# A change to a kernel

A Trainium2 kernel in raw Bass. Each change is traced through the code before it is run; then its result is given, and at the end why.

## The inputs

From the reference program:

~~~python
kernel_name = 'mk_xattn_ffn_d2_seqx_r4_33d37f'
~~~

The reference program's inputs, by name, type and shape:

~~~text
x: float32 [8, 256, 256]
ctx_1024: float32 [8, 256, 256]
L0_xattn_ln1_w: float32 [256]
L0_xattn_ln1_b: float32 [256]
L0_xattn_ln2_w: float32 [256]
L0_xattn_ln2_b: float32 [256]
L0_xattn_Wq: float32 [256, 1024]
L0_xattn_Wkv: float32 [256, 2048]
L0_xattn_Wo: float32 [1024, 256]
L0_ffn_w_router: float32 [16, 256]
L0_ffn_gate_up_proj: float32 [16, 256, 1024]
L0_ffn_down_proj: float32 [16, 512, 256]
L0_ffn_w_gate: float32 [512, 256]
L0_ffn_w_up: float32 [512, 256]
L0_ffn_w_down: float32 [256, 512]
L1_xattn_Wq: float32 [256, 256]
L1_xattn_bq: float32 [256]
L1_xattn_Wk: float32 [256, 256]
L1_xattn_bk: float32 [256]
L1_xattn_Wv: float32 [256, 256]
L1_xattn_bv: float32 [256]
L1_xattn_Wo: float32 [256, 256]
L1_xattn_bo: float32 [256]
L1_ffn_gate_w: float32 [8, 256]
L1_ffn_w_gate: float32 [8, 1024, 256]
L1_ffn_w_up: float32 [8, 1024, 256]
L1_ffn_w_down: float32 [8, 256, 1024]
~~~

## The kernel

This version passes the check below. Parts that the changes do not touch are left out, as marked.

~~~python
import math
from contextlib import ExitStack
import concourse.bass as bass
from concourse import mybir
F32 = mybir.dt.float32
F32R = mybir.dt.float32r
BF16 = mybir.dt.bfloat16
I32 = mybir.dt.int32
U32 = mybir.dt.uint32
ALU = mybir.AluOpType
ACT = mybir.ActivationFunctionType
AX = mybir.AxisListType
P = 128
# ... lines 14 to 18 left out
        self.eng, self.sem, self.n = eng, sem, 0
# ... lines 20 to 26 left out
def wait(eng, sem, value):
    if not isinstance(value, int) or value > 0:
        eng.wait_ge(sem, value)
# ... lines 30 to 42 left out
def attend_latents(nc, g, io):
    NB, S, D, KC = g.NB, g.S, g.D, g.KC
    N = 2 * S
    NC = N // P
    DH = 64
    PAIRS, GROUPS = 8, 4
    INNER = PAIRS * P
    QSCALE = 1.0 / DH ** 0.5
    with ExitStack() as ctx:
        def sb(name, shape, dt=F32):
            return ctx.enter_context(nc.sbuf_tensor(name, shape, dt))
        def psum(name, shape):
            return ctx.enter_context(nc.psum_tensor(name, shape, F32))
        def sem(name):
            return ctx.enter_context(nc.semaphore(name))
        ctx_in, lat, xn = sb("a_ctx_in", [P, 2, D]), sb("a_lat", [P, 2, D]), sb("a_xn", [P, 4, D])
        stats, mv, rstd = sb("a_stats", [P, 6, 6]), sb("a_mv", [P, 6, 2]), sb("a_rstd", [P, 6])
        var, tmp, guess = sb("a_var", [P, 4]), sb("a_tmp", [P, 4]), sb("a_guess", [P, 4], I32)
        affine, zeros = sb("a_affine", [P, 4, KC]), sb("a_zeros", [P, D])
        full = sb("a_full", [P, KC, N])
        kvT_h = [sb(f"a_kvT_h{i}", [P, KC, N], F32R) for i in range(2)]
        kvT_l = [sb(f"a_kvT_l{i}", [P, KC, N], F32R) for i in range(2)]
        PIECES, OUT_PIECES = GROUPS, 2
# ... lines 66 to 86 stand in the diff
        normed, inputs_turned, filled = sem("a_normed"), sem("a_inputs_turned"), sem("a_filled")
# ... lines 88 to 94 stand in the diff
        y_done, added = sem("a_y_done"), sem("a_added")
        x_dram = io["x"].rearrange("b (h p) d -> p b h d", p=P)
        c_dram = io["ctx_1024"].rearrange("b (h p) d -> p b h d", p=P)
        def after(b, r, bp, last):
            if r < PAIRS - 1:
                return b, r + 1, bp
            return None if last == 2 else (b + 1, 0, 1 - bp)
        def before(b, r, first):
# ... lines 103 to 108 stand in the diff
                def load(b):
                    wait(sp, loaded, 32 * b)
                    wait(sp, normed, b)
                    sp.dma_start(g.x[:, bass.ds(2 * b, 2), :], x_dram[:, bass.ds(b, 1)]).then_inc(loaded, 16)
                    sp.dma_start(ctx_in[:, :, :], c_dram[:, bass.ds(b, 1)]).then_inc(loaded, 16)
                def load_piece(i):
                    wait(sp, w_ready, i - 1)
                    if i < PIECES:
                        part = raw[i % 2][:, :].rearrange("p (w c n) -> p w c n", w=3, c=KC)
                        wq, wkv = io["L0_xattn_Wq"], io["L0_xattn_Wkv"]
                        for w, (src, at) in enumerate(((wq, 0), (wkv, 0), (wkv, INNER))):
                            at += 2 * P * i
                            sp.dma_start(part[:, w, :, :], src[:, at:at + 2 * P].rearrange("(c p) n -> p c n", p=P)
                                         ).then_inc(w_in[i % 2], 16)
                    else:
                        rows = slice((i - PIECES) * INNER // 2, (i - PIECES + 1) * INNER // 2)
                        sp.dma_start(raw[i % 2][:, 0:PAIRS * D // 2].rearrange("p (r n) -> p r n", r=PAIRS // 2),
                                     io["L0_xattn_Wo"][rows, :].rearrange("(r p) n -> p r n", p=P)
                                     ).then_inc(w_in[i % 2], 16)
                load(0)
                for i, name in enumerate(("L0_xattn_ln1_w", "L0_xattn_ln1_b", "L0_xattn_ln2_w", "L0_xattn_ln2_b")):
                    sp.dma_start(affine[:, i, :], io[name]).then_inc(const_in, 16)
                load_piece(0)
                load_piece(1)
# ... lines 133 to 139 stand in the diff
                    load(b)
                sp.wait_ge(stored, 16)
            @block.gpsimd
            def _(pool):
                def low_kv(b, bp, kc):
                    pool.wait_ge(kvh_set, KC * b + kc + 1)
                    pool.tensor_tensor(kvT_l[bp][:, kc, :], full[:, kc, :], kvT_h[bp][:, kc, :],
                                       ALU.subtract).then_inc(kvl_set, 1)
                def low_o(b, r):
                    pool.wait_ge(oh_set, PAIRS * b + r + 1)
                    pool.tensor_tensor(o_l[:, r, :], o_full[r % 4][:, :], o_h[:, r, :], ALU.subtract).then_inc(ol_set, 1)
                def split_piece(i):
# ... lines 152 to 156 left out
                    else:
                        full_w = raw[i % 2][:, 0:PAIRS * D // 2].rearrange("p (r n) -> p r n", r=PAIRS // 2)
                        rows = slice((i - PIECES) * PAIRS // 2, (i - PIECES + 1) * PAIRS // 2)
                        high, low = out_h[:, rows, :], out_l[:, rows, :]
                    pool.tensor_copy(high, full_w).then_inc(wh_set, 1)
                    pool.wait_ge(wh_set, i + 1)
# ... lines 163 to 180 stand in the diff
                    low_kv(0, 0, kc)
                for i in range(1, PIECES + OUT_PIECES):
                    split_piece(i)
                batches(pool, NB, step)
                for r in range(PAIRS - 2, PAIRS):
                    low_o(NB - 1, r)
            @block.tensor
            def _(pe):
                def threefold(out, pairs):
                    passes = [(s, m) for (sh, sl), (mh, ml) in pairs for s, m in ((sh, mh), (sh, ml), (sl, mh))]
                    for i, (s, m) in enumerate(passes):
                        ins = pe.matmul(out, s, m, start=(i == 0), stop=(i == len(passes) - 1))
                    return ins
                def project(out, which, r, bp, at):
# ... lines 195 to 311 stand in the diff
            def _(act):
                def high_kv(b, bp, kc):
                    act.wait_ge(filled, KC * b + kc + 1)
                    act.activation(kvT_h[bp][:, kc, :], full[:, kc, :], ACT.Copy).then_inc(kvh_set, 1)
# ... lines 316 to 343 stand in the diff
                    wait(act, o_done, s - 1)
# ... lines 345 to 355 stand in the diff
                        wait(act, y_done, b)
# ... lines 357 to 398 stand in the diff
            @block.vector
            def _(dve):
                link = Chain(dve, chain)
                PARTS = 19
                def seed_root(n):
                    link(dve.tensor_scalar(var[:, 0:n], mv[:, 0:4, 1] if n == 4 else mv[:, 4:6, 1], EPS, None, ALU.add))
                    link(dve.tensor_scalar(guess[:, 0:n], var[:, 0:n].bitcast(I32), 1, None, ALU.logical_shift_right))
                    link(dve.tensor_scalar(guess[:, 0:n], guess[:, 0:n], -1, 0x5f3759df, ALU.mult, ALU.add))
                def newton(n, src, dst, half):
                    if half == 0:
                        link(dve.tensor_tensor(tmp[:, 0:n], src, src, ALU.mult))
                        link(dve.tensor_tensor(tmp[:, 0:n], tmp[:, 0:n], var[:, 0:n], ALU.mult))
                    else:
                        link(dve.tensor_scalar(tmp[:, 0:n], tmp[:, 0:n], -0.5, 1.5, ALU.mult, ALU.add))
                        link(dve.tensor_tensor(dst, src, tmp[:, 0:n], ALU.mult))
                def prepare(b, part):
                    def rows(t):
# ... lines 416 to 450 left out
                    elif part in range(12, 18):
                        newton(2, guess[:, 0:2].bitcast(F32) if part < 14 else rstd[:, 4:6], rstd[:, 4:6], part % 2)
                    elif part == 18:
                        for t in range(2):
                            ins = dve.tensor_scalar(xn[:, 2 + t, :], lat[:, t, :], mv[:, 4 + t, 0:1],
                                                    rstd[:, 4 + t:5 + t], ALU.subtract, ALU.mult)
                        ins.then_inc(normed, 1)
                def fill(b, kc):
                    dve.wait_ge(inputs_turned, KC * b + kc + 1)
# ... lines 460 to 494 stand in the diff
                    wait(dve, ol_set, s - 3)
                    dve.tensor_copy(inverse_T[:, :], out_p[:, 1, :]).then_inc(invT_set, 1)
                    dve.wait_ge(invT_set, s + 1)
                    dve.tensor_tensor(o_full[r % 4][:, :], out_p[:, 0, :], inverse_T[:, :], ALU.mult).then_inc(o_set, 1)
# ... lines 499 to 546 stand in the diff
    def __init__(self, ctx, nc, g, name):
        def sb(what, shape, dt):
            return [ctx.enter_context(nc.sbuf_tensor(f"{name}_{what}{i}", shape, dt)) for i in range(2)]
        def sem(what):
            return ctx.enter_context(nc.semaphore(f"{name}_{what}"))
        self.g = g
        NT = g.NT
# ... lines 554 to 557 left out
        self.xn = sb("xn", [P, 2, g.D], F32)
        self.full = sb("full", [P, g.KC, g.S], F32)
        self.have_var, self.have_std, self.normed = sem("have_var"), sem("have_std"), sem("normed")
        self.turned, self.filled = sem("turned"), sem("filled")
# ... lines 562 to 572 left out
    def root(self, act):
        act.wait_ge(self.have_var, 1)
        act.activation(self.std[:, :], self.mv[:, :, 1], ACT.Sqrt, bias=self.g.eps[:, 0:1]).then_inc(self.have_std, 1)
# ... lines 576 to 582 left out
    def turn(self, pe, b, par):
        pe.wait_ge(self.normed, b + 1)
        wait(pe, self.filled, b - 1)
        for kc in range(self.g.KC):
            for t in range(2):
                ins = pe.transpose(self.ps[par][:, kc, t * P:(t + 1) * P],
                                   self.xn[par][:, t, kc * P:(kc + 1) * P], self.g.ident[:, :])
        ins.then_inc(self.turned, 1)
    def fill(self, dve, b, par):
        dve.wait_ge(self.turned, b + 1)
        dve.tensor_copy(self.full[par][:, :, :], self.ps[par][:, :, :]).then_inc(self.filled, 1)
    def take_high(self, act, b, par):
        act.wait_ge(self.filled, b + 1)
        act.activation(self.g.xT_h[:, :, bass.ds(b * self.g.S, self.g.S)], self.full[par][:, :, :],
                       ACT.Copy).then_inc(self.high, 1)
    def take_low(self, pool, b, par):
        at = bass.ds(b * self.g.S, self.g.S)
        pool.wait_ge(self.high, b + 1)
        pool.tensor_tensor(self.g.xT_l[:, :, at], self.full[par][:, :, :], self.g.xT_h[:, :, at],
                           ALU.subtract).then_inc(self.low, 1)
# ... lines 603 to 607 left out
def norm_and_route(nc, g, io):
    NB, KC, E = g.NB, g.KC, g.E
    with ExitStack() as ctx:
        def sem(name):
            return ctx.enter_context(nc.semaphore(name))
# ... lines 613 to 615 left out
        raw = [ctx.enter_context(nc.sbuf_tensor(f"c_raw{i}", w.shape, F32)) for i, w in enumerate(g.shared_h)]
        raw_in, wh_set, wl_set = [sem(f"c_raw_in{i}") for i in range(3)], sem("c_wh_set"), sem("c_wl_set")
        norm = Norm(ctx, nc, g, "c")
        with nc.Block() as block:
# ... lines 620 to 625 left out
            def _(pool):
                for i in range(3):
                    pool.wait_ge(wh_set, i + 1)
                    pool.tensor_tensor(g.shared_l[i][:, :, :], raw[i][:, :, :], g.shared_h[i][:, :, :], ALU.subtract).then_inc(wl_set, 1)
                batches(pool, NB, lambda b, par, first, last: norm.take_low(pool, b, par))
            @block.scalar
            def _(act):
                def keep(b, par):
                    act.wait_ge(norm.normed, b + 1)
                    act.activation(g.xn[:, bass.ds(2 * b, 2), :], norm.xn[par][:, :, :], ACT.Copy).then_inc(kept, 1)
                def take_logits(b, par):
                    act.wait_ge(logit_done, b + 1)
                    act.activation(g.logits[:, bass.ds(2 * b, 2), :], logit_ps[par][:, :, :],
                                   ACT.Copy).then_inc(logit_set, 1)
# ... lines 640 to 644 left out
                for i in range(3):
                    act.wait_ge(raw_in[i], 16)
                    act.activation(g.shared_h[i][:, :, :], raw[i][:, :, :], ACT.Copy).then_inc(wh_set, 1)
# ... lines 648 to 652 left out
            def _(pe):
                def route(b, par):
                    pe.wait_ge(norm.filled, b + 1)
# ... lines 656 to 683 left out
def run_mixture(nc, g, io):
    NB, S, NT, E, D, KC, F, BLOCKS = g.NB, g.S, g.NT, g.E, g.D, g.KC, g.F, g.BLOCKS
    FC = F // P
    N = 512
    TILES = N // P
    GROUPS = NT // TILES
    EARLY = 3
    AHEAD = 3
    with ExitStack() as ctx:
        def sb(name, shape, dt=F32):
            return ctx.enter_context(nc.sbuf_tensor(name, shape, dt))
        def psum(name, shape):
            return ctx.enter_context(nc.psum_tensor(name, shape, F32))
        def sem(name):
            return ctx.enter_context(nc.semaphore(name))
        top, score = sb("r_top", [P, NT]), sb("r_score", [P, NT])
        order, first = sb("r_order", [P, E]), sb("r_first", [P, NT])
# ... lines 701 to 712 left out
        rows, rowsT = [sb(f"e_rows{i}", [P, D]) for i in range(AHEAD)], [sb(f"e_rowsT{i}", [P, KC, P]) for i in range(2)]
# ... lines 714 to 719 left out
        xn = [sb(f"g_xn{i}", [P, 2, D]) for i in range(2)]
# ... lines 721 to 731 left out
        high, low, summed, added = sem("s_high"), sem("s_low"), sem("s_summed"), sem("s_added")
# ... lines 733 to 738 left out
        routed = [sem(f"g_routed{i}") for i in range(GROUPS)]
# ... lines 740 to 746 left out
        with nc.Block() as block:
            @block.sync
            def _(sp):
# ... lines 750 to 756 left out
                def load_rows(j):
                    wait(sp, rows_turned, j - AHEAD + 1)
                    sp.dma_start(rows[j % AHEAD][:, :], rows_dram[:, j, :]).then_inc(rows_in[j % AHEAD], 16)
# ... lines 760 to 775 left out
            def _(pool):
# ... lines 777 to 785 left out
                for t in range(NT):
                    pool.wait_ge(scaled, t + 1)
                    pool.indirect_dma_start(g.rows_in[:, :], bass.IndirectOffsetOnAxis(ap=g.row_of[:, t:t + 1], axis=0),
                                            g.xn[:, t, :], None).then_inc(scattered, 16)
                for n, (high_w, low_w) in enumerate(splits):
                    pool.wait_ge(wh_set, n + 1)
                    pool.tensor_tensor(low_w[:, :, :], raw[n][:, :, :], high_w[:, :, :], ALU.subtract).then_inc(wl_set, 1)
# ... lines 793 to 797 left out
                for t in range(NT):
                    if t < TILES * EARLY:
                        pool.wait_ge(added, t // TILES + 1)
# ... lines 801 to 806 left out
            def _(pe):
                def product(out, i, n, done):
                    grp, c = n // FC, n % FC
                    at = slice(grp * N, (grp + 1) * N)
# ... lines 811 to 815 left out
                    ins.then_inc(done, 1)
                def down(grp):
                    pe.wait_ge(low, FC * (grp + 1))
                    wait(pe, added, grp)
# ... lines 820 to 843 left out
                def expand(out, j, half, done):
                    for f in range(FC):
                        at = half * F + f * P
# ... lines 847 to 849 left out
                    ins.then_inc(done, 1)
# ... lines 851 to 892 left out
            def _(act):
# ... lines 894 to 908 left out
                def apply(b):
# ... lines 910 to 912 left out
                    for t in range(2):
                        i = b % 2 * 2 + t
                        ins = act.activation(xn[b % 2][:, t, :], g.x[:, 2 * b + t, :], ACT.Identity,
                                             bias=shift[grp % 2][:, i:i + 1], scale=rstd[grp % 2][:, i:i + 1])
# ... lines 917 to 953 left out
            def _(dve):
# ... lines 955 to 1018 left out
                def add(grp):
# ... lines 1020 to 1022 left out
                    for i in range(2):
                        at = slice(grp * TILES + 2 * i, grp * TILES + 2 * i + 2)
# ... lines 1025 to 1053 left out
                def low_x(b):
                    dve.wait_ge(xh_set, b + 1)
                    at = slice(b * S, (b + 1) * S)
# ... lines 1057 to 1089 left out
def attend_context(nc, g, io):
    NB, S, D, KC = g.NB, g.S, g.D, g.KC
    HEADS, DH, PAD = 16, 16, 32
    FOUR, STEPS, PER = 4, 8, P // DH
    with ExitStack() as ctx:
        def sb(name, shape, dt=F32):
            return ctx.enter_context(nc.sbuf_tensor(name, shape, dt))
        def psum(name, shape):
            return ctx.enter_context(nc.psum_tensor(name, shape, F32))
        def sem(name):
            return ctx.enter_context(nc.semaphore(name))
# ... lines 1101 to 1109 left out
        probs = [sb(f"h_probs{i}", [P, FOUR, S]) for i in range(4)]
        probsT = [sb(f"h_probsT{i}", [P, PER, 2, S]) for i in range(2)]
        v = [sb(f"h_v{i}", [P, 2, HEADS, PAD]) for i in range(2)]
        negmax, total = sb("h_negmax", [P, 4, FOUR]), sb("h_total", [P, KC, 2, PER])
        one_inverse = sb("h_one_inverse", [P, KC, 2, PER])
        inverse = [sb(f"h_inverse{i}", [P, 2, PER, DH]) for i in range(KC)]
        scale_T, o_full = sb("h_scale_T", [P, KC, S]), [sb(f"h_o{i}", [P, S]) for i in range(KC)]
        o_h, o_l = sb("h_o_h", [P, KC, S], F32R), sb("h_o_l", [P, KC, S], F32R)
        scores = [psum(f"h_scores{i}", [P, 2, 2, S]) for i in range(2)]
        turned_p = [psum(f"h_turned{i}", [P, 2, 2, P]) for i in range(2)]
        proj, out_p = psum("h_proj", [P, 2, S]), psum("h_out", [P, 2, S])
        ctx_in, zeroed, chain, mask_set = sem("h_ctx_in"), sem("h_zeroed"), sem("h_chain"), sem("h_mask_set")
        ctxh_set, ctxl_set = sem("h_ctxh_set"), sem("h_ctxl_set")
        q_done, q_set, k_done, k_set, kz_set = sem("h_q_done"), sem("h_q_set"), sem("h_k_done"), sem("h_k_set"), sem("h_kz_set")
        v_done, v_set = sem("h_v_done"), sem("h_v_set")
        scored, max_set, exp_set = sem("h_scored"), sem("h_max_set"), sem("h_exp_set")
        turned, evened = [sem(f"h_turned{i}") for i in range(2)], [sem(f"h_evened{i}") for i in range(2)]
        recip_set, inv_set = sem("h_recip_set"), sem("h_inv_set")
        o_done, scaleT_set, o_set, oh_set, ol_set = sem("h_o_done"), sem("h_scaleT_set"), sem("h_o_set"), sem("h_oh_set"), sem("h_ol_set")
        y_done, added, biased = sem("h_y_done"), sem("h_added"), sem("h_biased")
# ... lines 1130 to 1155 left out
                def low_o(b, m):
                    pool.wait_ge(oh_set, KC * b + m + 1)
                    pool.tensor_tensor(o_l[:, m, :], o_full[m][:, :], o_h[:, m, :], ALU.subtract).then_inc(ol_set, 1)
# ... lines 1159 to 1193 left out
                def set_q(b):
                    act.wait_ge(q_done, b + 1)
                    for m in range(KC):
                        ins = act.activation(q[b % 2][:, m, :], proj[:, m, :], ACT.Identity, bias=bias_q[:, m:m + 1])
                    ins.then_inc(q_set, 1)
# ... lines 1199 to 1215 left out
                def high_o(b, m):
                    act.wait_ge(o_set, KC * b + m + 1)
                    if m == 0:
                        wait(act, y_done, b)
                    act.activation(o_h[:, m, :], o_full[m][:, :], ACT.Copy).then_inc(oh_set, 1)
# ... lines 1221 to 1240 left out
                def threefold(out, stationary, moving, kcs):
                    passes = [(s, m) for kc in kcs
                              for s, m in ((stationary(kc)[0], moving(kc)[0]), (stationary(kc)[0], moving(kc)[1]),
                                           (stationary(kc)[1], moving(kc)[0]))]
                    for i, (s, m) in enumerate(passes):
                        ins = pe.matmul(out, s, m, start=(i == 0), stop=(i == len(passes) - 1))
                    return ins
                def project_k(b):
                    wait(pe, v_set, b)
                    pe.wait_ge(ctxl_set, b + 1)
                    for m in range(KC):
                        ins = threefold(proj[:, m, :],
                                        lambda kc: (w_h[WK][:, kc, m * P:(m + 1) * P], w_l[WK][:, kc, m * P:(m + 1) * P]),
                                        lambda kc: (ctx_h[b % 2][:, kc, :], ctx_l[b % 2][:, kc, :]), range(KC))
                    ins.then_inc(k_done, 1)
                def project_q(b):
                    at = slice(b * S, (b + 1) * S)
                    pe.wait_ge(k_set, b + 1)
                    for m in range(KC):
                        ins = threefold(proj[:, m, :],
                                        lambda kc: (w_h[WQ][:, kc, m * P:(m + 1) * P], w_l[WQ][:, kc, m * P:(m + 1) * P]),
                                        lambda kc: (g.xT_h[:, kc, at], g.xT_l[:, kc, at]), range(KC))
                    ins.then_inc(q_done, 1)
# ... lines 1264 to 1358 left out
                def maximum(b, s):
                    dve.wait_ge(scored, STEPS * b + s + 1)
                    dve.tensor_reduce(negmax[:, s % 4, :], scores[s % 2][:, :, :, :].rearrange("p j e k -> p (j e) k"), AX.X, ALU.max,
                                      negate=True).then_inc(max_set, 1)
# ... lines 1363 to 1370 left out
                def invert(b, m):
                    n = KC * b + m
                    dve.wait_ge(exp_set, 4 * n + 4)
                    wait(dve, inv_set, n - 1)
                    dve.reciprocal(one_inverse[:, m, :, :], total[:, m, :, :]).then_inc(recip_set, 1)
                def set_out(b, m):
                    n = KC * b + m
                    dve.wait_ge(o_done, n + 1)
                    dve.tensor_copy(scale_T[:, m, :], out_p[:, 1, :]).then_inc(scaleT_set, 1)
                    dve.wait_ge(scaleT_set, n + 1)
                    wait(dve, ol_set, n - 1)
                    dve.tensor_tensor(o_full[m][:, :], out_p[:, 0, :], scale_T[:, m, :], ALU.mult).then_inc(o_set, 1)
# ... lines 1383 to 1417 left out
def norm_and_gate(nc, g, io):
    NB, S, KC, E = g.NB, g.S, g.KC, g.E2
    with ExitStack() as ctx:
        def sem(name):
            return ctx.enter_context(nc.semaphore(name))
# ... lines 1423 to 1499 left out
def choose_and_run(nc, g, io):
    NB, S, D, KC, E, SLOTS = g.NB, g.S, g.D, g.KC, g.E2, g.SLOTS
    ROWS = NB * E
    CHUNKS = g.I // P
    N = NB * SLOTS
    TILES = N // P
    W = 2 * KC * P + D
    RAWS = 4
    with ExitStack() as ctx:
        def sb(name, shape, dt=F32):
            return ctx.enter_context(nc.sbuf_tensor(name, shape, dt))
        def psum(name, shape):
            return ctx.enter_context(nc.psum_tensor(name, shape, F32))
        def sem(name):
            return ctx.enter_context(nc.semaphore(name))
        peak, total, inverse = sb("t_peak", [P, 2 * NB]), sb("t_total", [P, 2 * NB]), sb("t_inverse", [P, 2 * NB])
# ... lines 1516 to 1524 left out
        rows = sb("n_rows", [P, TILES, D])
# ... lines 1526 to 1744 left out
    g.NB, g.S, g.D = io["x"].shape
    g.KC, g.NT = g.D // P, g.NB * g.S // P
# ... lines 1747 to 1750 left out
    g.I, g.SLOTS = chunks * P, g.S // g.E2 * 2
# ... lines 1752 to 1758 left out
        g.ident, g.eps = keep(whole, "ident", [P, P]), keep(whole, "eps", [P, 1])
# ... lines 1760 to 1826 left out
~~~

## The check

Each version is built for the chip and then run in the instruction-level simulator with its race detector on. The run must end, and the outputs must be finite and agree with the reference within bounds. A version can fail by a data race, a semaphore race, a deadlock, NaN or inf, wrong values, a read of memory that it has not written, or a refusal by the build. The simulator fills memory that was never written with NaN and refuses most reads of bytes that still belong to an earlier tile.

## Change 1, to the kernel above

~~~diff
--- before.py
+++ after.py
@@ -66,21 +66,20 @@
         raw = [sb(f"a_raw{i}", [P, 3 * KC * N // 2]) for i in range(2)]
         w_h, w_l = sb("a_w_h", [P, 3, KC, INNER], F32R), sb("a_w_l", [P, 3, KC, INNER], F32R)
         out_h, out_l = sb("a_out_h", [P, PAIRS, D], F32R), sb("a_out_l", [P, PAIRS, D], F32R)
-        k_hl = [[sb(f"a_k_hl{i}{h}", [P, N], F32R) for h in range(2)] for i in range(2)]
-        q_hh = [sb(f"a_q_hh{i}", [P, 2, S], F32R) for i in range(2)]
-        q_l = [sb(f"a_q_l{i}", [P, 2, S], F32R) for i in range(2)]
+        k_h, k_l = [sb(f"a_k_h{i}", [P, N], F32R) for i in range(2)], [sb(f"a_k_l{i}", [P, N], F32R) for i in range(2)]
+        q_h, q_l = [sb(f"a_q_h{i}", [P, S], F32R) for i in range(2)], [sb(f"a_q_l{i}", [P, S], F32R) for i in range(2)]
         halves = [slice(0, DH), slice(DH, P)]
         v = [sb(f"a_v{i}", [P, NC, 2 * P]) for i in range(2)]
         probs = [sb(f"a_p{i}", [P, N]) for i in range(4)]
         probsT = [[sb(f"a_pT{i}{h}", [P, NC, S]) for h in range(2)] for i in range(2)]
-        negmax, total, inverse = sb("a_negmax", [P, 4]), sb("a_total", [P, 2, 2, 2]), sb("a_inverse", [P, 2, 2, 2])
+        negmax, total, inverse = sb("a_negmax", [P, 2, 2]), sb("a_total", [P, 2, 2, 2]), sb("a_inverse", [P, 2, 2, 2])
         inverses = [sb(f"a_inverses{i}", [P, 2, 2, DH]) for i in range(2)]
         inverse_T, o_full = sb("a_inverse_T", [P, S]), [sb(f"a_o{i}", [P, S]) for i in range(4)]
         o_h, o_l = sb("a_o_h", [P, PAIRS, S], F32R), sb("a_o_l", [P, PAIRS, S], F32R)
-        scores = [psum(f"a_s{i}", [P, N]) for i in range(2)]
+        scores = [psum(f"a_s{i}", [P, 2, N]) for i in range(2)]
         turned_p = [psum(f"a_t{i}", [P, NC, P]) for i in range(2)]
-        out_p, k_p, v_p = psum("a_out_p", [P, 2, S]), psum("a_k_p", [P, N]), psum("a_v_p", [P, 2, 2 * P])
-        q_p = psum("a_q_p", [P, N])
+        out_p, proj = psum("a_out_p", [P, 2, S]), psum("a_proj", [P, N])
+        v_p = proj[:, :].rearrange("p (c n) -> p c n", c=2)
         loaded, const_in, zeroed, stored = sem("a_loaded"), sem("a_const_in"), sem("a_zeroed"), sem("a_stored")
         w_in = [sem(f"a_w_in{i}") for i in range(2)]
         wh_set, w_ready, ident_set, chain = sem("a_wh_set"), sem("a_w_ready"), sem("a_ident_set"), sem("a_chain")
@@ -88,7 +87,7 @@
         kvh_set, kvl_set = sem("a_kvh_set"), sem("a_kvl_set")
         q_done, k_done, v_done = sem("a_q_done"), sem("a_k_done"), sem("a_v_done")
         qh_set, ql_set, kh_set, kl_set, v_set = sem("a_qh_set"), sem("a_ql_set"), sem("a_kh_set"), sem("a_kl_set"), sem("a_v_set")
-        s_done, t_done, o_done = sem("a_s_done"), sem("a_t_done"), sem("a_o_done")
+        s_done, t_done, o_done = sem("a_s_done"), [sem(f"a_t_done{i}") for i in range(2)], sem("a_o_done")
         max_set, exp_set, inv_set, spread_set = sem("a_max_set"), sem("a_exp_set"), sem("a_inv_set"), sem("a_spread_set")
         even_set, odd_set, o_set = sem("a_even_set"), sem("a_odd_set"), sem("a_o_set")
         invT_set, oh_set, ol_set = sem("a_invT_set"), sem("a_oh_set"), sem("a_ol_set")
@@ -103,6 +102,10 @@
             if r:
                 return b, r - 1
             return None if first else (b - 1, PAIRS - 1)
+        def before_that(b, r, first):
+            if r >= 2:
+                return b, r - 2
+            return None if first else (b - 1, PAIRS + r - 2)
         with nc.Block() as block:
             @block.sync
             def _(sp):
@@ -133,7 +136,7 @@
                 load(1)
                 for i in range(2, PIECES + OUT_PIECES):
                     load_piece(i)
-                sp.wait_ge(zeroed, 3)
+                sp.wait_ge(zeroed, 1)
                 sp.dma_start(g.rows_in.rearrange("(j p) d -> p j d", p=P),
                              zeros[:, :].unsqueeze(1).to_broadcast([P, g.BLOCKS, D])).then_inc(stored, 16)
                 with sp.Fori(2, NB) as b:
@@ -163,18 +166,15 @@
                     pool.tensor_tensor(low, full_w, high, ALU.subtract).then_inc(w_ready, 1)
                 def step(b, bp, first, last):
                     for r in range(PAIRS):
-                        if r in (5, 6) and last < 2:
-                            low_kv(b + 1, 1 - bp, r - 5)
-                        if r >= 2:
-                            low_o(b, r - 2)
-                        elif not first:
-                            low_o(b - 1, PAIRS + r - 2)
+                        done = before_that(b, r, first)
+                        if done:
+                            low_o(*done)
+                        if r in (4, 5) and last < 2:
+                            low_kv(b + 1, 1 - bp, r - 4)
                 pool.memset(g.ident[:, :], 0.0).then_inc(ident_set, 1)
                 pool.wait_ge(ident_set, 1)
                 pool.affine_select(out=g.ident[:, :], in_=g.ident[:, :], compare_op=ALU.not_equal, fill=1.0,
                                    base=0, pattern=[[-1, P]], channel_multiplier=1).then_inc(ident_set, 1)
-                for par in range(2):
-                    pool.memset(q_l[par][:, :, :].bitcast(F32), 0.0).then_inc(zeroed, 1)
                 pool.memset(zeros[:, :], 0.0).then_inc(zeroed, 1)
                 split_piece(0)
                 for kc in range(KC):
@@ -195,117 +195,108 @@
                     cols = slice(r * P, (r + 1) * P)
                     return threefold(out, [((w_h[:, which, kc, cols], w_l[:, which, kc, cols]),
                                             (kvT_h[bp][:, kc, at], kvT_l[bp][:, kc, at])) for kc in range(KC)])
-                def project_q(b, r, bp):
-                    project(q_p[:, 0:S], 0, r, bp, slice(S, N)).then_inc(q_done, 1)
-                def project_k(b, r, bp, starting):
+                def project_q(b, r, bp, starting):
                     if starting:
                         pe.wait_ge(w_ready, r // 2 + 1)
-                    wait(pe, kl_set, PAIRS * b + r)
-                    project(k_p[:, :], 1, r, bp, slice(0, N)).then_inc(k_done, 1)
+                    if r == 0:
+                        pe.wait_ge(kvl_set, KC * b + KC)
+                    project(proj[:, 0:S], 0, r, bp, slice(S, N)).then_inc(q_done, 1)
+                def project_k(b, r, bp):
+                    pe.wait_ge(ql_set, PAIRS * b + r + 1)
+                    project(proj[:, :], 1, r, bp, slice(0, N)).then_inc(k_done, 1)
                 def project_v(b, group, half, bp, starting):
-                    m = PAIRS * b + 2 * group + half
                     if starting:
                         pe.wait_ge(w_ready, group + 1)
-                    if group == 0:
-                        pe.wait_ge(kvl_set, KC * b + KC)
-                    wait(pe, v_set, m)
                     cols = slice(2 * P * group, 2 * P * (group + 1))
                     for c2 in range(2):
                         keys = slice((2 * half + c2) * P, (2 * half + c2 + 1) * P)
                         ins = threefold(v_p[:, c2, :], [((kvT_h[bp][:, kc, keys], kvT_l[bp][:, kc, keys]),
                                                          (w_h[:, 2, kc, cols], w_l[:, 2, kc, cols])) for kc in range(KC)])
                     ins.then_inc(v_done, 1)
-                def score(b, r, j):
-                    h, rows = j // 2, slice(j % 2 * P, (j % 2 + 1) * P)
-                    if j == 0:
+                def score(b, r, half):
+                    n, at = 2 * (PAIRS * b + r) + half, slice(half * P, (half + 1) * P)
+                    if half == 0:
                         pe.wait_ge(ql_set, PAIRS * b + r + 1)
                         pe.wait_ge(kl_set, PAIRS * b + r + 1)
-                    wait(pe, exp_set, 4 * (PAIRS * b + r) + j - 1)
-                    pe.matmul(scores[j % 2][:, :], q_hh[r % 2][:, h, rows], k_hl[r % 2][h][:, :], start=True, stop=False)
-                    pe.matmul(scores[j % 2][:, :], q_l[r % 2][:, h, rows], k_hl[r % 2][h][:, :],
-                              start=False, stop=True).then_inc(s_done, 1)
-                def turn(b, r, j):
-                    s = PAIRS * b + r
-                    pe.wait_ge(exp_set, 4 * s + j + 1)
-                    wait(pe, odd_set if j % 2 else even_set, 2 * s + j // 2)
-                    for c in range(NC):
-                        ins = pe.transpose(turned_p[j % 2][:, c, :], probs[j][:, c * P:(c + 1) * P], g.ident[:, :])
-                    ins.then_inc(t_done, 1)
+                    wait(pe, exp_set, n - 1)
+                    for i, (s, m) in enumerate(((q_h, k_h), (q_h, k_l), (q_l, k_h))):
+                        for h, rows in enumerate(halves):
+                            ins = pe.matmul(scores[half][:, h, :], s[r % 2][rows, at], m[r % 2][rows, :],
+                                            start=(i == 0), stop=(i == 2))
+                    ins.then_inc(s_done, 1)
+                def turn(b, r, half):
+                    n = 2 * (PAIRS * b + r) + half
+                    pe.wait_ge(exp_set, n + 1)
+                    for h, free in enumerate((even_set, odd_set)):
+                        wait(pe, free, n)
+                        for c in range(NC):
+                            ins = pe.transpose(turned_p[h][:, c, :], probs[2 * half + h][:, c * P:(c + 1) * P], g.ident[:, :])
+                        ins.then_inc(t_done[h], 1)
                 def attend(b, r):
                     s = PAIRS * b + r
                     pe.wait_ge(even_set, 2 * s + 2)
                     pe.wait_ge(odd_set, 2 * s + 2)
                     pe.wait_ge(v_set, s + 2 - r % 2)
-                    pe.wait_ge(spread_set, s + 1)
                     wait(pe, o_set, s)
-                    for half in range(2):
-                        pe.transpose(out_p[:, 1, half * P:(half + 1) * P], inverses[r % 2][:, half, :, :], g.ident[:, :])
                     for c in range(NC):
                         for h in range(2):
                             at = r % 2 * P + h * DH
                             ins = pe.matmul(out_p[h * DH:(h + 1) * DH, 0, :], v[r // 2 % 2][:, c, at:at + DH],
                                             probsT[r % 2][h][:, c, :], start=(c == 0), stop=(c == NC - 1))
+                    pe.wait_ge(spread_set, s + 1)
+                    for half in range(2):
+                        ins = pe.transpose(out_p[:, 1, half * P:(half + 1) * P], inverses[r % 2][:, half, :, :], g.ident[:, :])
                     ins.then_inc(o_done, 1)
                 def turn_inputs(b, kc):
                     pe.wait_ge(normed, b + 1)
                     for t in range(4):
-                        ins = pe.transpose(q_p[:, t * P:(t + 1) * P], xn[:, t, kc * P:(kc + 1) * P], g.ident[:, :])
+                        ins = pe.transpose(proj[:, t * P:(t + 1) * P], xn[:, t, kc * P:(kc + 1) * P], g.ident[:, :])
                     ins.then_inc(inputs_turned, 1)
                 def project_out(b):
                     pe.wait_ge(w_ready, PIECES + OUT_PIECES)
                     pe.wait_ge(ol_set, PAIRS * (b + 1))
                     for t in range(2):
                         at = slice(t * P, (t + 1) * P)
-                        ins = threefold(q_p[:, t * D:(t + 1) * D], [((o_h[:, r, at], o_l[:, r, at]),
+                        ins = threefold(proj[:, t * D:(t + 1) * D], [((o_h[:, r, at], o_l[:, r, at]),
                                                                      (out_h[:, r, :], out_l[:, r, :])) for r in range(PAIRS)])
                     ins.then_inc(y_done, 1)
                 def step(b, bp, first, last):
                     for r in range(PAIRS):
                         prev, nxt = before(b, r, first), after(b, r, bp, last)
                         score(b, r, 0)
+                        pe.wait_ge(kl_set, PAIRS * b + r + 1)
+                        if r == 2:
+                            wait(pe, added, b)
+                        if r in (4, 5) and last < 2:
+                            pe.wait_ge(filled, KC * (b + 1) + r - 3)
+                        project_v(b, r // 2, r % 2, bp, first and bp == 0)
                         if prev:
-                            turn(*prev, 2)
+                            turn(*prev, 1)
                         if nxt:
-                            project_k(*nxt, first and bp == 0)
+                            pe.wait_ge(v_set, PAIRS * b + r + 1)
+                            project_q(*nxt, first and bp == 0)
                         score(b, r, 1)
-                        if prev:
-                            turn(*prev, 3)
+                        turn(b, r, 0)
                         if nxt:
-                            if r == 3:
-                                wait(pe, added, b)
-                            if r in (5, 6) and last < 2:
-                                pe.wait_ge(filled, KC * (b + 1) + r - 4)
-                            project_q(*nxt)
-                        score(b, r, 2)
-                        turn(b, r, 0)
-                        group = r // 2 + 1
-                        if group < GROUPS:
-                            project_v(b, group, r % 2, bp, first and bp == 0)
-                        elif last < 2:
-                            project_v(b + 1, 0, r % 2, 1 - bp, False)
-                        score(b, r, 3)
+                            project_k(*nxt)
                         if prev:
                             attend(*prev)
-                        turn(b, r, 1)
-                        if r == 2 and not first:
-                            pe.wait_ge(ql_set, PAIRS * b + r + 2)
-                            project_out(b - 1)
-                        if r in (4, 5) and last < 2:
-                            pe.wait_ge(ql_set, PAIRS * b + r + 2)
-                            turn_inputs(b + 1, r - 4)
+                        if nxt:
+                            if (r == 1 and not first) or (r in (3, 4) and last < 2):
+                                pe.wait_ge(kl_set, PAIRS * b + r + 2)
+                            if r == 1 and not first:
+                                project_out(b - 1)
+                            if r in (3, 4) and last < 2:
+                                turn_inputs(b + 1, r - 3)
                 pe.wait_ge(ident_set, 2)
                 for kc in range(KC):
                     wait(pe, filled, kc)
                     turn_inputs(0, kc)
-                pe.wait_ge(zeroed, 2)
                 pe.wait_ge(kvl_set, KC)
-                project_k(0, 0, 0, True)
-                project_q(0, 0, 0)
-                project_v(0, 0, 0, 0, True)
-                project_v(0, 0, 1, 0, True)
+                project_q(0, 0, 0, True)
+                project_k(0, 0, 0)
                 batches(pe, NB, step)
-                turn(NB - 1, PAIRS - 1, 2)
-                turn(NB - 1, PAIRS - 1, 3)
+                turn(NB - 1, PAIRS - 1, 1)
                 attend(NB - 1, PAIRS - 1)
                 project_out(NB - 1)
             @block.scalar
@@ -316,28 +307,23 @@
                 def set_q(b, r):
                     s = PAIRS * b + r
                     act.wait_ge(q_done, s + 1)
-                    wait(act, s_done, 4 * s - 4)
-                    for h in range(2):
-                        for half in halves:
-                            ins = act.activation(q_hh[r % 2][half, h, :], q_p[halves[h], 0:S], ACT.Copy, scale=QSCALE)
-                    ins.then_inc(qh_set, 1)
+                    wait(act, s_done, 2 * s - 2)
+                    act.activation(q_h[r % 2][:, :], proj[:, 0:S], ACT.Copy, scale=QSCALE).then_inc(qh_set, 1)
                 def set_k(b, r):
-                    act.wait_ge(k_done, PAIRS * b + r + 1)
-                    for h, half in enumerate(halves):
-                        ins = act.activation(k_hl[r % 2][h][half, :], k_p[half, :], ACT.Copy)
-                    ins.then_inc(kh_set, 1)
-                def set_v(b, group, half):
-                    m = PAIRS * b + 2 * group + half
-                    act.wait_ge(v_done, m + 1)
-                    wait(act, o_done, m - half - 2)
-                    act.activation(v[group % 2][:, 2 * half:2 * half + 2, :], v_p[:, :, :], ACT.Copy).then_inc(v_set, 1)
-                def exponent(b, r, j):
-                    n = 4 * (PAIRS * b + r) + j
-                    act.wait_ge(max_set, n + 1)
-                    wait(act, t_done, n - 3)
-                    wait(act, inv_set, PAIRS * b + r - 1)
-                    act.activation(probs[j][:, :], scores[j % 2][:, :], ACT.Exp, bias=negmax[:, j:j + 1],
-                                   accum_out=total[:, r % 2, j % 2, j // 2:j // 2 + 1]).then_inc(exp_set, 1)
+                    s = PAIRS * b + r
+                    act.wait_ge(k_done, s + 1)
+                    wait(act, s_done, 2 * s - 2)
+                    act.activation(k_h[r % 2][:, :], proj[:, :], ACT.Copy).then_inc(kh_set, 1)
+                def exponent(b, r, half, h):
+                    n = 2 * (PAIRS * b + r) + half
+                    if h == 0:
+                        act.wait_ge(max_set, n + 1)
+                        wait(act, t_done[1], n - 1)
+                        wait(act, inv_set, PAIRS * b + r - 1)
+                    ins = act.activation(probs[2 * half + h][:, :], scores[half][:, h, :], ACT.Exp,
+                                         bias=negmax[:, half, h:h + 1], accum_out=total[:, r % 2, half, h:h + 1])
+                    if h == 1:
+                        ins.then_inc(exp_set, 1)
                 def spread(b, r):
                     s = PAIRS * b + r
                     act.wait_ge(inv_set, s + 1)
@@ -345,11 +331,12 @@
                     act.activation(inverses[r % 2][:, :, :, :],
                                    inverse[:, r % 2, :, :].unsqueeze(3).to_broadcast([P, 2, 2, DH]),
                                    ACT.Copy).then_inc(spread_set, 1)
-                def set_even(b, r, j):
+                def set_even(b, r, half):
                     s = PAIRS * b + r
-                    act.wait_ge(t_done, 4 * s + j + 1)
+                    act.wait_ge(t_done[0], 2 * s + half + 1)
                     wait(act, o_done, s - 1)
-                    act.activation(probsT[r % 2][j // 2][:, :, 0:P], turned_p[0][:, :, :], ACT.Copy).then_inc(even_set, 1)
+                    act.activation(probsT[r % 2][0][:, :, half * P:(half + 1) * P], turned_p[0][:, :, :],
+                                   ACT.Copy).then_inc(even_set, 1)
                 def high_o(b, r):
                     act.wait_ge(o_set, PAIRS * b + r + 1)
                     if r == 0:
@@ -357,42 +344,29 @@
                     act.activation(o_h[:, r, :], o_full[r % 4][:, :], ACT.Copy).then_inc(oh_set, 1)
                 def step(b, bp, first, last):
                     for r in range(PAIRS):
-                        prev, nxt = before(b, r, first), after(b, r, bp, last)
-                        exponent(b, r, 0)
+                        prev, nxt, done = before(b, r, first), after(b, r, bp, last), before_that(b, r, first)
+                        exponent(b, r, 0, 0)
+                        exponent(b, r, 0, 1)
                         if prev:
-                            set_even(*prev, 2)
-                        if r == 6 and last < 2:
-                            high_kv(b + 1, 1 - bp, 1)
+                            set_even(*prev, 1)
+                            spread(*prev)
+                        if nxt:
+                            set_q(*nxt[:2])
+                        set_even(b, r, 0)
+                        if done:
+                            high_o(*done)
+                        if r in (4, 5) and last < 2:
+                            high_kv(b + 1, 1 - bp, r - 4)
+                        exponent(b, r, 1, 0)
                         if nxt:
                             set_k(*nxt[:2])
-                        exponent(b, r, 1)
-                        if prev:
-                            spread(*prev)
-                        if r == 5 and last < 2:
-                            high_kv(b + 1, 1 - bp, 0)
-                        if nxt:
-                            set_q(*nxt[:2])
-                        exponent(b, r, 2)
-                        set_even(b, r, 0)
-                        exponent(b, r, 3)
-                        group = r // 2 + 1
-                        if group < GROUPS:
-                            set_v(b, group, r % 2)
-                        elif last < 2:
-                            set_v(b + 1, 0, r % 2)
-                        if r >= 2:
-                            high_o(b, r - 2)
-                        elif not first:
-                            high_o(b - 1, PAIRS + r - 2)
+                        exponent(b, r, 1, 1)
                 for kc in range(KC):
                     high_kv(0, 0, kc)
-                act.wait_ge(zeroed, 2)
+                set_q(0, 0)
                 set_k(0, 0)
-                set_q(0, 0)
-                set_v(0, 0, 0)
-                set_v(0, 0, 1)
                 batches(act, NB, step)
-                set_even(NB - 1, PAIRS - 1, 2)
+                set_even(NB - 1, PAIRS - 1, 1)
                 spread(NB - 1, PAIRS - 1)
                 high_o(NB - 1, PAIRS - 2)
                 high_o(NB - 1, PAIRS - 1)
@@ -460,35 +434,34 @@
                     wait(dve, kvl_set, KC * (b - 1) + kc + 1)
                     for which in range(2):
                         at = slice(which * S, (which + 1) * S)
-                        ins = dve.tensor_scalar(full[:, kc, at], q_p[:, at], affine[:, 2 * which, kc:kc + 1],
+                        ins = dve.tensor_scalar(full[:, kc, at], proj[:, at], affine[:, 2 * which, kc:kc + 1],
                                                 affine[:, 2 * which + 1, kc:kc + 1], ALU.mult, ALU.add)
                     ins.then_inc(filled, 1)
                 def low_q(b, r):
                     dve.wait_ge(qh_set, PAIRS * b + r + 1)
-                    for h, half in enumerate(halves):
-                        ins = dve.scalar_tensor_tensor(q_l[r % 2][half, h, :], q_p[half, 0:S], QSCALE,
-                                                       q_hh[r % 2][half, h, :], ALU.mult, ALU.subtract)
-                    ins.then_inc(ql_set, 1)
+                    dve.scalar_tensor_tensor(q_l[r % 2][:, :], proj[:, 0:S], QSCALE, q_h[r % 2][:, :],
+                                             ALU.mult, ALU.subtract).then_inc(ql_set, 1)
                 def low_k(b, r):
                     dve.wait_ge(kh_set, PAIRS * b + r + 1)
-                    for h, half in enumerate(halves):
-                        ins = dve.tensor_tensor(k_hl[r % 2][h][halves[1 - h], :], k_p[half, :],
-                                                k_hl[r % 2][h][half, :], ALU.subtract)
-                    ins.then_inc(kl_set, 1)
-                def maximum(b, r, j):
-                    dve.wait_ge(s_done, 4 * (PAIRS * b + r) + j + 1)
-                    dve.tensor_reduce(negmax[:, j:j + 1], scores[j % 2][:, :], AX.X, ALU.max,
-                                      negate=True).then_inc(max_set, 1)
+                    dve.tensor_tensor(k_l[r % 2][:, :], proj[:, :], k_h[r % 2][:, :], ALU.subtract).then_inc(kl_set, 1)
+                def set_v(b, group, half):
+                    m = PAIRS * b + 2 * group + half
+                    dve.wait_ge(v_done, m + 1)
+                    wait(dve, o_done, m - half - 2)
+                    dve.tensor_copy(v[group % 2][:, 2 * half:2 * half + 2, :], v_p[:, :, :]).then_inc(v_set, 1)
+                def maximum(b, r, half):
+                    dve.wait_ge(s_done, 2 * (PAIRS * b + r) + half + 1)
+                    dve.tensor_reduce(negmax[:, half, :], scores[half][:, :, :], AX.X, ALU.max, negate=True).then_inc(max_set, 1)
                 def invert(b, r):
                     s = PAIRS * b + r
-                    dve.wait_ge(exp_set, 4 * s + 4)
+                    dve.wait_ge(exp_set, 2 * s + 2)
                     wait(dve, spread_set, s - 1)
                     dve.reciprocal(inverse[:, r % 2, :, :], total[:, r % 2, :, :]).then_inc(inv_set, 1)
-                def set_odd(b, r, j):
+                def set_odd(b, r, half):
                     s = PAIRS * b + r
-                    dve.wait_ge(t_done, 4 * s + j + 1)
+                    dve.wait_ge(t_done[1], 2 * s + half + 1)
                     wait(dve, o_done, s - 1)
-                    dve.tensor_copy(probsT[r % 2][j // 2][:, :, P:2 * P], turned_p[1][:, :, :]).then_inc(odd_set, 1)
+                    dve.tensor_copy(probsT[r % 2][1][:, :, half * P:(half + 1) * P], turned_p[1][:, :, :]).then_inc(odd_set, 1)
                 def set_out(b, r):
                     s = PAIRS * b + r
                     dve.wait_ge(o_done, s + 1)
@@ -499,48 +472,47 @@
                 def add(b):
                     dve.wait_ge(y_done, b + 1)
                     rows = g.x[:, bass.ds(2 * b, 2), :]
-                    dve.tensor_tensor(rows, rows, q_p[:, :].rearrange("p (t d) -> p t d", t=2), ALU.add).then_inc(added, 1)
+                    dve.tensor_tensor(rows, rows, proj[:, :].rearrange("p (t d) -> p t d", t=2), ALU.add).then_inc(added, 1)
                 def step(b, bp, first, last):
                     def between(r, j):
-                        if last < 2 and 4 * r + j < PARTS:
-                            prepare(b + 1, 4 * r + j)
+                        for part in range(8 * r + 2 * j, 8 * r + 2 * j + 2):
+                            if last < 2 and part < PARTS:
+                                prepare(b + 1, part)
                     for r in range(PAIRS):
-                        prev, nxt = before(b, r, first), after(b, r, bp, last)
-                        maximum(b, r, 0)
-                        if prev:
-                            invert(*prev)
-                        between(r, 0)
-                        maximum(b, r, 1)
-                        if nxt:
-                            low_k(*nxt[:2])
-                        if prev:
-                            set_odd(*prev, 3)
-                        between(r, 1)
-                        maximum(b, r, 2)
-                        if nxt:
-                            low_q(*nxt[:2])
-                        between(r, 2)
-                        maximum(b, r, 3)
-                        if prev:
-                            set_out(*prev)
-                        set_odd(b, r, 1)
-                        between(r, 3)
+                        prev, nxt, done = before(b, r, first), after(b, r, bp, last), before_that(b, r, first)
                         if r == 2 and not first:
                             add(b - 1)
                         if r in (4, 5) and last < 2:
                             fill(b + 1, r - 4)
+                        maximum(b, r, 0)
+                        set_v(b, r // 2, r % 2)
+                        if prev:
+                            set_odd(*prev, 1)
+                            invert(*prev)
+                        between(r, 0)
+                        if done:
+                            set_out(*done)
+                        if nxt:
+                            low_q(*nxt[:2])
+                        between(r, 1)
+                        maximum(b, r, 1)
+                        set_odd(b, r, 0)
+                        between(r, 2)
+                        if nxt:
+                            low_k(*nxt[:2])
+                        between(r, 3)
                 dve.memset(g.eps[:, :], EPS)
                 for part in range(PARTS):
                     prepare(0, part)
                 dve.wait_ge(const_in, 64)
                 for kc in range(KC):
                     fill(0, kc)
-                dve.wait_ge(zeroed, 2)
+                low_q(0, 0)
                 low_k(0, 0)
-                low_q(0, 0)
                 batches(dve, NB, step)
+                set_odd(NB - 1, PAIRS - 1, 1)
                 invert(NB - 1, PAIRS - 1)
-                set_odd(NB - 1, PAIRS - 1, 3)
+                set_out(NB - 1, PAIRS - 2)
                 set_out(NB - 1, PAIRS - 1)
                 add(NB - 1)
 class Norm:
~~~

### Trace

**Step 1. Hunks in order.**
- Buffers: `k_hl`/`q_hh` become `k_h`, `k_l`, `q_h`, `q_l`. `negmax` is [P,2,2]. `scores` is two tensors of [P,2,N]. `k_p`, `v_p`, `q_p` merge into `proj`, with `v_p` a view.
- `t_done` becomes two semaphores, and `before_that` is new.
- SP waits `zeroed` 1 instead of 3.
- Pool: `low_o` goes through `before_that`, `low_kv` moves to r 4 and 5, and the `q_l` memsets go.
- PE: `project_*`, `score`, `turn`, `attend`, step order, prologue and tail.
- ACT: `set_q`, `set_k`, `exponent`, `set_even`, step order. `set_v` leaves.
- DVE: `fill`, `low_q`, `low_k`, `set_v`, `maximum`, `set_odd`, `add`, step order, two `prepare` parts per slot.

**Step 2. Space and shapes.** S=256 and N=512. PSUM: scores 2×2 banks, turned 2×1, out 1, proj 1, which is 8. Before it was 2+2+1+3, also 8. SBUF shrinks, because the q tensors halve. `scores[half][:, h, :]` is 2 KiB, one bank per h.

**Step 3. Removed zero fill.** Could `q_l` be read unwritten? `low_q` writes all of `q_l[r % 2][:, :]`, and `score` waits `ql_set` ≥ s+1. `k_l` is written whole by `low_k`, under `kl_set` ≥ s+1. The remaining `zeroed` increment is the memset of `zeros`; SP waits for exactly it. No printed wait for 2 survives.

**Step 4. Score matmuls.** Contraction is over `rows` 0:64 or 64:128, the same partitions in both operands, all F32R. Do two row tiles write one bank at once? The Trainium skill's PSUM page makes that a collision. Here h=0 always writes bank 0 of the pair and h=1 bank 1, so each bank sees one row tile. The `start=(i == 0)` of h=1 clears only its own bank. The three products hh, hl, lh give the split product. The old stacked form had the same three terms.

**Step 5. Ownership of `proj`,** with s = 8b+r. PE sequence in a step:
- `project_v(s)` after `kl_set` ≥ s+1. `kl_set` follows `kh_set`, so both readers of the k values are finished.
- `project_q(s+1)` after `v_set` ≥ s+1, the DVE read.
- `project_k(s+1)` after `ql_set` ≥ s+2. `low_q` itself waits `qh_set`, so ACT and DVE do not read the bank together.
- The next write waits `kl_set` ≥ s+2. `project_out` at r=1 and `turn_inputs` at r=3,4 carry that wait explicitly.

After `project_out(b-1)` the next writer is `project_v` at r=2, behind `wait(pe, added, b)`; `add(b-1)` takes `added` to b. After `turn_inputs(b+1,0)` comes `project_v` at r=4, behind `filled` ≥ 2(b+1)+1; r=5 wants +2. For b=0 these are 3 and 4, the counts of `fill(1,0)` and `fill(1,1)`. Prologue: `kvl_set` ≥ 2 implies both fills read `proj`. Tail: `project_out(NB-1)` waits all `ol_set`, downstream of `attend`, which waited `v_set`. Every transition has a wait.

**Step 6. Scores, negmax, probs, total.** `score(s,0)` waits `exp_set` ≥ 2s-1, the finish of exponent (s-1,0). `score(s,1)` waits 2s, exponent (s-1,1). `exp_set` rises on h=1 only, but ACT is strict FIFO. `maximum` waits for the score, so overwriting `negmax[:, half, :]` comes after its last bias read. `probs` reuse: n=2s waits `t_done[1]` ≥ 2s-1, the turn of (s-1,0); n=2s+1 waits 2s. The h=0 transposes precede h=1 in PE order, and matmuls complete in order. `total[r%2]` waits `inv_set` ≥ s-1, the inversion of s-2. The slot [half,h] matches the old [j%2, j//2].

**Step 7. turned_p and probsT.** `turn` number n waits `even_set` ≥ n and `odd_set` ≥ n, all earlier evacuations. For s=0 half 0, n=0 and the wait is skipped; half 1 needs 1, from `set_even(0,0)`. `set_even(s,·)` waits `o_done` ≥ s-1, so attend(s-2), the last reader of that parity, is finished. `turned_p[h]`, `probsT[..][h]` and `v` column `h*DH` agree.

**Step 8. attend order.** Do transposes placed last damage the sums in columns 0:256 of the same bank? They clear bits, not data, and no accumulation remains open. `o_done` rides on the last transpose. The next attend(s) waits `o_set` ≥ s, so `set_out(s-1)` has left the bank.

**Step 9. v.** `set_v(s)` on DVE waits `o_done` ≥ s-2 (even) or s-3 (odd). For s=4 that is 2, attends 0 and 1, the users of group 0. `attend(s-1)` for even r wants `v_set` ≥ s+1, supplied by step s. The reader of the last half comes after `project_v(s)` on PE, so no inversion.

**Step 10. Deadlock, middle step s.**
- DVE `maximum(s,0)` needs score(s,0). `set_v` needs v_done. `set_odd(prev,1)` needs turn(prev,1), which needs `exp_set` 2s from the previous step. `invert` is free. `set_out(s-2)` needs `o_done` ≥ s-1, from PE step s-1.
- ACT `spread(prev)` waits that invert. `set_q` waits project_q, which waits `set_v`. `set_even(s,0)` waits turn(s,0), which needs `odd_set` 2s and `exp_set` 2s+1, both earlier. `high_o(s-2)` waits the set_out placed before `low_q`.
- PE `project_k` waits `low_q`, placed before `maximum(s,1)`. `set_k` needs project_k, and `s_done` ≥ 2s from scores earlier on PE. `attend(s-1)` needs spread s and `o_set` ≥ s-1. No edge points later.

**Step 11. Batch edge.** At r=1, project_out needs `ol_set` 8b. set_out(b-1,7), high_o and low_o all sit in step r=1 of their queues, and attend(b-1,7) in PE r=0. `high_o(b,0)` sits at r=2 and waits `y_done` ≥ b, raised at the end of PE r=1. `fill` at r=4 follows turn_inputs at the end of r=3. Part 18 falls at r=2, j=1, so `normed` is in time. `project_q(b+1,0)` waits `kvl_set`; its low_kv is at r=4,5.

**Step 12. prepare speed-up.** xn for b+1 is written while batch b runs. Could PE still read xn of b? fill(b,1), earlier on DVE, waited for those transposes. Adjacent parts already run back to back in the prologue. Its body is partly left out, as is `batches`.

**Step 13. Tail.** PE attend(7) waits `o_set` 8NB-1. DVE runs set_odd, invert, set_out(6), set_out(7), while in-step set_out ended at pair 5. ACT and Pool finish pairs 6 and 7. Counts match, none doubled.

**Step 14. Operands.** `low_q` and `low_k` have one PSUM input each. `maximum` reads two banks in one instruction, which trn2 allows. Each changed semaphore has one incrementing engine.

**Step 15. Weighing.** No fault found. The riskiest new access is the shared `proj` bank, above all `project_v` after `project_out` or `turn_inputs`; it is closed by `wait(pe, added, b)` and the `filled` wait. Residual risk lies in the unseen `batches` and `prepare` bodies. The forecast is a pass.

Verdict before the run: it passes the check (chance of passing: 87 in 100).

### Result

The version passed the check. It also gave the right result on a Trainium2 chip.

## Why change 1 passed

A near version failed with a data race:

~~~text
RaceCondition: Single-core race (core 0)
READ(a_w_h) without proper synchronization with prior op WRITE(a_w_h) which is Pool instruction #13, but this READ is only synchronized with Pool instructions through #12.
Prior Instruction I-125 :  PL TensorCopy wait:S[a_w_in1]>=48 out=[dt.float32r@a_w_h_set+256:[[6144, 128], [1024, 6], [1, 256]]] in=[dt.float32@a_raw1_set:[[1536, 128], [1, 1536]]]  update:S[a_wh_set]++1
[cut]
~~~

From that version to this one:

~~~diff
--- before.py
+++ after.py
@@ -196,11 +196,11 @@
                     return threefold(out, [((w_h[:, which, kc, cols], w_l[:, which, kc, cols]),
                                             (kvT_h[bp][:, kc, at], kvT_l[bp][:, kc, at])) for kc in range(KC)])
-                def project_q(b, r, bp):
+                def project_q(b, r, bp, starting):
+                    if starting:
+                        pe.wait_ge(w_ready, r // 2 + 1)
                     if r == 0:
                         pe.wait_ge(kvl_set, KC * b + KC)
                     project(proj[:, 0:S], 0, r, bp, slice(S, N)).then_inc(q_done, 1)
-                def project_k(b, r, bp, starting):
-                    if starting:
-                        pe.wait_ge(w_ready, r // 2 + 1)
+                def project_k(b, r, bp):
                     pe.wait_ge(ql_set, PAIRS * b + r + 1)
                     project(proj[:, :], 1, r, bp, slice(0, N)).then_inc(k_done, 1)
@@ -275,9 +275,9 @@
                         if nxt:
                             pe.wait_ge(v_set, PAIRS * b + r + 1)
-                            project_q(*nxt)
+                            project_q(*nxt, first and bp == 0)
                         score(b, r, 1)
                         turn(b, r, 0)
                         if nxt:
-                            project_k(*nxt, first and bp == 0)
+                            project_k(*nxt)
                         if prev:
                             attend(*prev)
@@ -294,7 +294,6 @@
                     turn_inputs(0, kc)
                 pe.wait_ge(kvl_set, KC)
-                pe.wait_ge(w_ready, 1)
-                project_q(0, 0, 0)
-                project_k(0, 0, 0, True)
+                project_q(0, 0, 0, True)
+                project_k(0, 0, 0)
                 batches(pe, NB, step)
                 turn(NB - 1, PAIRS - 1, 1)
~~~

The easiest place to break was the first read of each weight piece. The change turns the order around: `project_q(*nxt, ...)` now comes before `project_k(*nxt)`, and `project_v` no longer runs a group ahead, so the query projection is the first reader of a new piece. The line that keeps this right is `pe.wait_ge(w_ready, r // 2 + 1)` inside `project_q`. At r=1 of the first batch it asks `w_ready` ≥ 2 before pair 2 reads columns 256 to 383 of `w_h`.

In the near version that wait stood in `project_k`. Until then PE had asked only for `w_ready` ≥ 1, also in `project_v(0, 0, ...)`. The message names Pool's TensorCopy into `a_w_h_set+256` from `a_raw1_set`, which is `split_piece(1)`'s high copy, and PE was ordered only through Pool #12. The part of the message shown does not print the reader; in the code PE's first read past column 255 of `w_h` is `project_q` for pair 2. In the kernel before the change every such read was covered: `project_v` ran one group ahead, so at r=0 it was the first reader of piece 1 and asked `w_ready` ≥ 2 itself, and `project_k(*nxt, ...)`, with its own wait, was issued before `project_q(*nxt)`.

The rule, from the message and the code: inside one `nc.Block`, a read of what another engine writes there needs a wait that covers the write, and a wait issued later on the same queue cannot cover it. The shared `proj` bank holds too, through PE's waits on `v_set`, `ql_set`, `kl_set`, `added` and `filled`, and in the prologue `kvl_set`.

The trace in hindsight. Steps 5 to 11 carried the forecast: the hand-over of `proj`, the reuse counts and the order across queues all recount correctly.

There is a gap: no step tested `w_ready`. Step 1 lists `project_*`, but the first read of each weight piece was never matched to a wait, though that is where the near version broke. Step 15 places the remaining risk in `batches` and `prepare` only. The missing check is short: `project_q` waits 2, 3 and 4 before pairs 2, 4 and 6.

Step 12 rested on the left-out body of `prepare`. The simulator pass and the correct chip result leave no sign of the faults doubted in steps 12 and 15.

To carry over. When a change reorders two routines that read the same staged buffer, find the new first reader of each piece and check that the ready wait is issued before it, not in the routine that used to come first.
